# A change to a kernel

A Trainium2 kernel in Tile for eight cores. Each change is traced through the code before it is run; then its result is given, and at the end why.

## The inputs

From the reference program:

~~~python
kernel_name = 'mk_decoder_postln_d1_seqx_r8_a50914'
~~~

The reference program's inputs, by name, type and shape, before any split over the cores:

~~~text
x: bfloat16 [32, 128, 128]
ctx_1024: bfloat16 [32, 128, 128]
L0_attn_W_q: bfloat16 [128, 128]
L0_attn_W_k: bfloat16 [128, 128]
L0_attn_W_v: bfloat16 [128, 128]
L0_attn_W_o: bfloat16 [128, 128]
L0_attn_W_down_kv: bfloat16 [128, 32]
L0_attn_W_up_k: bfloat16 [32, 128]
L0_attn_W_up_v: bfloat16 [32, 128]
L0_xattn_Wv: bfloat16 [128, 128]
L0_xattn_bv: bfloat16 [128]
L0_xattn_Wo: bfloat16 [128, 128]
L0_xattn_bo: bfloat16 [128]
L0_ffn_ln_g: bfloat16 [128]
L0_ffn_ln_b: bfloat16 [128]
L0_ffn_router_w: bfloat16 [128, 8]
L0_ffn_eg: bfloat16 [8, 128]
L0_ffn_eb: bfloat16 [8, 128]
L0_ffn_W1: bfloat16 [8, 128, 512]
L0_ffn_b1: bfloat16 [8, 512]
L0_ffn_W2: bfloat16 [8, 128, 512]
L0_ffn_b2: bfloat16 [8, 512]
L0_ffn_Wo: bfloat16 [8, 512, 128]
L0_ffn_bo: bfloat16 [8, 128]
~~~

## The kernel

This version passes the check below. Parts that the changes do not touch are left out, as marked.

~~~python
import contextlib
import numpy as np
from concourse import mybir, bass, dve_ops
F32 = mybir.dt.float32
BF = mybir.dt.bfloat16
FH = mybir.dt.float16
I32 = mybir.dt.int32
U32 = mybir.dt.uint32
ALU = mybir.AluOpType
# ... lines 10 to 16 stand in the diff
    return {"x": (m, None, None), "ctx_1024": (m, None, None)}
def _pack(parts):
    off, cols, o = {}, [], 0
    for n, a in parts:
        a = np.asarray(a)
        full = np.zeros((128, a.shape[1]), a.dtype)
        full[: a.shape[0]] = a
        off[n] = (o, o + a.shape[1])
        cols.append(full)
        o += a.shape[1]
    return off, np.ascontiguousarray(np.concatenate(cols, axis=1))
def _consts():
# ... lines 29 to 35 left out
    for half in range(2):
        for hp in range(2):
# ... lines 38 to 42 left out
    tri8 = np.kron(np.eye(4), np.pad(np.triu(np.ones((8, 8)), 1), ((0, 24), (0, 24))))
    row0 = np.zeros((128, 128)); row0[0] = 1
# ... lines 45 to 76 left out
def kernel(tc, ins, outs):
    nc = tc.nc
    A = lambda n: ins["L0_attn_" + n]
    X = lambda n: ins["L0_xattn_" + n]
    Fi = lambda n: ins["L0_ffn_" + n]
    x, ctx, out = ins["x"], ins["ctx_1024"], outs[0]
    mm = nc.tensor.matmul
    V = nc.vector
    PO = nc.gpsimd
    tt, ts, stt = V.tensor_tensor, V.tensor_scalar, V.scalar_tensor_tensor
    act = nc.scalar.activation
    SC = float(1.0 / np.sqrt(128.0))
    def mmx(out, lhsT, rhs, start, stop, **k):
        mm(out, lhsT=lhsT, rhs=rhs, start=start, stop=stop, skip_group_check=True, **k)
    def bc(ap, shape):
        return ap.to_broadcast(shape)
    def row(ap):
        return ap.rearrange("p (o t) -> p o t", o=1)
    with tc.sbuf_pool(name="sb", bufs=1) as P1, tc.sbuf_pool(name="sb2", bufs=3) as P2, contextlib.ExitStack() as ctx_stack:
        def sb(shape, dt, name):
# ... lines 97 to 103 stand in the diff
        for nm, (off, arr), dt in (("e32", e32, F32), ("l32", l32, F32), ("l16", l16, FH)):
            dram = nc.inline_tensor(arr, name="c" + nm)
            t = sb(list(arr.shape), dt, "c" + nm)
# ... lines 107 to 109 left out
        def K(n, r0=0, r1=128):
            t, a, b = ctab[n]
            return t[r0:r1, a:b]
        xt = sb([128, 4, 128], BF, "xt")
        wk = sb([128, 128], BF, "wk"); wv = sb([128, 128], BF, "wv"); wq = sb([128, 128], BF, "wq")
        wd = sb([128, 32], BF, "wd"); wu = sb([64, 2, 128], BF, "wu"); wo = sb([128, 128], BF, "wo")
        ct = sb([128, 4, 128], BF, "ct"); xwv = sb([128, 128], BF, "xwv"); xwo = sb([128, 128], BF, "xwo")
        cols = sb([128, 3], BF, "cols"); rw = sb([128, 8], BF, "rw"); bor = sb([128, 128], BF, "bor")
# ... lines 118 to 123 stand in the diff
        S(out=wk[:], in_=A("W_k")[:, :])
        C(out=wv[:], in_=A("W_v")[:, :])
        S(out=xt[:], in_=x.rearrange("b s d -> s b d"))
# ... lines 127 to 129 left out
        S(out=wq[:], in_=A("W_q")[:, :])
        S(out=cq[0][0][:], in_=cq[0][1][:, :])
# ... lines 132 to 137 left out
        S(out=xwv[:], in_=X("Wv")[:, :])
        S(out=xwo[:], in_=X("Wo")[:, :])
# ... lines 140 to 146 left out
        epst = sb([128, 2], F32, "epst")
        V.memset(epst[:, 0:1], 1e-5)
        V.memset(epst[:, 1:2], 1e-10)
        S(out=bor[0:1, :], in_=X("bo").rearrange("(o p) -> o p", o=1))
        S(out=rw[:], in_=Fi("router_w")[:, :])
        S(out=eg8[:, 0, :], in_=Fi("eg")[:, :])
        S(out=eg8[:, 1, :], in_=Fi("eb")[:, :])
        S(out=b18[0:8, :], in_=Fi("b1")[:, :])
        S(out=b28[:], in_=Fi("b2")[:, :])
        S(out=bo8[0:8, :], in_=Fi("bo")[:, :])
        S(out=W1[:], in_=Fi("W1").rearrange("e d h -> d e h"))
        S(out=W2[:], in_=Fi("W2").rearrange("e d h -> d e h"))
        S(out=W3[:].rearrange("p e c d -> p (e c) d"), in_=Fi("Wo").rearrange("e (c p) d -> p (e c) d", p=128))
        stW = [[sb([128, 2, 512], BF, f"stA{k}"), sb([128, 4, 128], BF, f"stB{k}")] for k in range(NOVB)]
        ident = identh[:]
        vx = sb([128, 4, 16, 2, 9], FH, "vx")
        Mp = sb([128, 4, 128], FH, "Mp")
        PO.memset(Mp[:], 0.0)
# ... lines 165 to 176 stand in the diff
            ST = sb([128, 256], BF, "ST")
            V.tensor_copy(out=ST[:], in_=st_ps[:])
            xT_ps = psum([128, 512])
            for b in range(4):
                mmx(xT_ps[:, b * 128:(b + 1) * 128], xt[:, b, :], ident, b == 0, b == 3)
            mt_ps = psum([64, 128])
# ... lines 183 to 188 left out
            xT = sb([128, 512], BF, "xT")
# ... lines 190 to 203 left out
            for bh in range(2):
                sl = slice(256 * bh, 256 * bh + 256)
                mmx(k_ps[:, bh, 0:256], Ak[:], xT[:, sl], True, True)
            for bh in range(2):
                sl = slice(256 * bh, 256 * bh + 256)
                act(out=kT[:, sl], in_=k_ps[:, bh, 0:256], func=AF.Copy)
                for j in range(4):
                    (V if bh == 0 else PO).tensor_scalar(out=km[:, j, sl], in0=kT[:, sl], scalar1=K("mask")[:, j:j + 1], scalar2=None, op0=ALU.mult)
            av_ps = psum([128, 128])
            mmx(av_ps[:], MT[:], wu[:, 1, :], True, True)
            act(out=Av[:], in_=av_ps[:], func=AF.Copy)
            v_ps = psum([128, 4, 128])
            for b in range(4):
# ... lines 217 to 226 stand in the diff
                for j in range(4):
                    for k in range(2):
                        for b in range(2):
                            for h in range(2):
                                bb = 2 * bp + b
                                mmx(s2[64 * h:64 * h + 64, k, :].rearrange("p (b j t) -> p b j t", b=2, j=4)[:, b, j, :],
                                    km[32 * g:32 * g + 32, j, bb * 128 + 64 * h:bb * 128 + 64 * h + 64],
                                    qx[32 * g:32 * g + 32, bb, h, k, :], j == 0 and b == 0, j == 3 and b == 1, tile_position=(32 * g, 64 * h))
                pr = rot([128, 2, 2, 4, 64], FH, "pr")
                sd = rot([128, 512], FH, "sd")
                tt(out=sd[:].rearrange("p (q t) -> p q t", t=64), in0=s2[:, 0, :].rearrange("p (q t) -> p q t", t=64), in1=bc(row(K("dec")), [128, 8, 64]), op=ALU.mult)
                act(out=pr[:, 1].rearrange("p b j t -> p (b j t)"), in_=s2[:, 1, :], func=AF.Exp, scale=K("scol"))
                act(out=pr[:, 0].rearrange("p b j t -> p (b j t)"), in_=sd[:], func=AF.Exp, scale=SC)
                return pr
            def pv(bp, g, pr, o_ps):
                for b in range(2):
                    for jj in range(2):
                        pair = 2 * g + jj
                        for k in range(2):
                            for hp in range(2):
                                oo = o_ps[64 * hp:64 * hp + 64, b, pair]
# ... lines 248 to 265 stand in the diff
                oT = rot([128, 2, 128], FH, "oT")
# ... lines 267 to 295 stand in the diff
            def xat_a(bp):
                b0 = 2 * bp
                g_ps = psum([128, 2, 32])
                for b in range(2):
                    for g in range(4):
                        mmx(g_ps[32 * g:32 * g + 32, b, :], x1h[:, b0 + b, 32 * g:32 * g + 32], ct[:, b0 + b, 32 * g:32 * g + 32], b == 0, b == 1, tile_position=(0, 32 * g))
                bs = slice(b0, b0 + 2)
                stt(out=gm[:, bs, :], in0=g_ps[:], scalar=SC, in1=bc(row(K("neg")), [128, 2, 32]), op0=ALU.mult, op1=ALU.add)
                V.tensor_reduce(out=nmx[:, bs], in_=gm[:, bs, :], axis=AX.X, op=ALU.max, negate=True)
                for b in range(b0, b0 + 2):
                    act(out=pe[:, b, :], in_=gm[:, b, :], func=AF.Exp, bias=nmx[:, b:b + 1], accum_out=sm[:, b:b + 1])
            def xat_b(bp):
                b0 = 2 * bp
                bs = slice(b0, b0 + 2)
                V.reciprocal(out=rsm[:, bs, 0], in_=sm[:, bs])
                tt(out=bd[:, bs, :], in0=pe[:, bs, :], in1=bc(rsm[:, bs], [128, 2, 32]), op=ALU.mult)
                o1_ps = psum([128, 256])
                for b in range(2):
# ... lines 314 to 320 stand in the diff
            PO.tensor_scalar(out=GCr[:, 128:136], in0=rwf[:], scalar1=colf[:, 1:2], scalar2=None, op0=ALU.mult)
            PO.tensor_scalar(out=GCr[:, 0:128], in0=K("cent"), scalar1=colf[:, 1:2], scalar2=None, op0=ALU.mult)
            wT = sb([128, 2, 128], BF, "wT"); cT = sb([128, 512], BF, "cT"); vpT = sb([128, 512], FH, "vpT")
            GC = sb([128, 264], FH, "GC"); brow = sb([128, 8], F32, "brow"); egT = sb([128, 6, 8], F32, "egT"); B2x = sb([128, 8, 4, 128], BF, "B2x")
            rh = GC[:, 128:136]
            def prep(n):
# ... lines 327 to 344 left out
                if n == 3:
# ... lines 346 to 351 left out
                    V.tensor_copy(out=brow[:], in_=gc_ps[:, 264:272])
                    eg_ps = psum([128, 6, 8])
                    for w in range(2):
                        mmx(eg_ps[:, w, :], eg8[:, w, :], identh[0:8, 0:8], w == 0, False)
                    for c in range(4):
                        mmx(eg_ps[:, 2 + c, :], b28[:, c * 128:(c + 1) * 128], identh[0:8, 0:8], False, c == 3)
                    V.tensor_copy(out=egT[:], in_=eg_ps[:])
# ... lines 359 to 457 stand in the diff
            for j in range(3):
                mmx(R_ps[:, j + 1:4, :], K("ones"), bc(M[:, j:j + 1, :], [128, 3 - j, 8]), False, False)
# ... lines 460 to 489 stand in the diff
            Pst = sb([128, 8, 4, 128], FH, "Pst")
# ... lines 491 to 541 stand in the diff
                    tt(out=t3[:, :, c, :], in0=oh[:, :, c, :], in1=t2[:], op=ALU.mult)
                V.tensor_reduce(out=os_[:].rearrange("p a b -> p (a b)"), in_=t3[:].rearrange("p a b c -> p (a b) c"), axis=AX.X, op=ALU.add)
                PO.tensor_copy(out=Bx[:], in_=bc(B[:].rearrange("p (k o) -> p k o", o=1), [128, NOVB, 64]))
            def overflow_params():
                eo_ps = psum([128, 6, NOVB])
                for w in range(2):
                    mmx(eo_ps[:, w, :], eg8[:, w, :], B[0:8, :], w == 0, False)
# ... lines 549 to 551 left out
                for i in range(NOVT):
                    for hf in range(2):
                        PO.tensor_copy(out=B2o[:, i, :, 64 * hf:64 * hf + 64], in_=bc(egO[:, 2:6, 2 * i + hf:2 * i + hf + 1], [128, 4, 64]))
            def overflow_p(j):
                for c in range(2):
                    ts(out=Pov[c][:, j, :], in0=K("iov"), scalar1=os_[:, j, c:c + 1], scalar2=None, op0=ALU.is_equal)
# ... lines 558 to 569 stand in the diff
                    mmx(xg[:, 0:128], xh[:, j, :], Pj(t, j), j == 0, False)
                for j in range(4):
                    if t < 8:
                        mmx(xg[:, 128:129], Pj(t, j), gate[:, j, t:t + 1], False, j == 3)
                    else:
                        for c in range(2):
                            mmx(xg[:, 128:129], Pov[c][:, j, i * 128:(i + 1) * 128], g12h[:, j, c:c + 1], False, j == 3 and c == 1)
                xe = rot([128, 128], BF, "xe")
                if t < 8:
                    act(out=xe[:], in_=xg[:, 0:128], func=AF.Identity, scale=egT[:, 0, t:t + 1], bias=egT[:, 1, t:t + 1])
                else:
                    for hf in range(2):
                        k = 2 * i + hf
# ... lines 583 to 621 stand in the diff
                h = st[t]["h"]
                y = psum([128, 128])
                mmx(y[:], st[t]["sel"], bo8[:], True, False)
                for c in range(4):
                    if t < 8:
                        mmx(y[:], h[:, c, :], W3[:, t, c, :], False, c == 3)
                    else:
                        for hf in range(2):
                            mmx(y[64 * hf:64 * hf + 64, :], h[:, c, 64 * hf:64 * hf + 64], stW[2 * i + hf][1][:, c, :], False, c == 3, tile_position=(0, 64 * hf))
                ys = rot([128, 128], FH, "ys")
                ts(out=ys[:], in0=y[:], scalar1=1e4, scalar2=-1e4, op0=ALU.min, op1=ALU.max)
                st[t]["ys"] = ys
# ... lines 634 to 671 stand in the diff
        every = sb([128, 8, 4, 128], BF, "every")
        with tc.collective(replica_groups=[list(range(8))], shared_outs=[every[:]], sems=1) as cc:
            (recv,) = cc.sems
            n = cc.remote_dma_broadcast_einops(every[:], mine[:], remote_sem=recv, repeat="R p a b -> S p R a b")
            cc.wait_inc(recv, n, acquire=[every[:]])
        nc.sync.dma_start(out=out.rearrange("b s d -> (b s) d").rearrange("(r p j) d -> p r (j d)", r=8, j=4), in_=every[:].rearrange("p r j d -> p r (j d)"))
~~~

## The check

Each version is built for the chip and then run in the instruction-level simulator with its race detector on. The run must end, and the outputs must be finite and agree with the reference within bounds. A version can fail by a data race, a semaphore race, a deadlock, NaN or inf, wrong values, a read of memory that it has not written, or a refusal by the build. The simulator fills memory that was never written with NaN and refuses most reads of bytes that still belong to an earlier tile. Tile gives a tile its slot at its first write; tiles of one tag take their slots in the order in which the code first writes them, while other ready work may be reordered; a deadlock over slots is found when the kernel is built.

## Change 1, to the kernel above

~~~diff
--- before.py
+++ after.py
@@ -10,7 +10,7 @@
 AF = mybir.ActivationFunctionType
 AX = mybir.AxisListType
 ET = mybir.EngineType
-NOVT = 4
+NOVT = 3
 NOVB = 2 * NOVT
 def input_shard_spec():
     m = ("core_a", "core_b", "hbm")
@@ -97,7 +97,7 @@
             return P1.tile(shape, dt, name=name)
         def rot(shape, dt, name):
             return P2.tile(shape, dt, name=name)
-        nc.scalar.preload_act_table_set("natural_log_exp_and_others")
+        nc.scalar.preload_act_table_set("exp_and_others")
         e32, l32, l16 = _consts()
         ctab = {}
         cq = []
@@ -118,6 +118,8 @@
         eg8 = sb([8, 2, 128], BF, "eg8"); b18 = sb([128, 512], BF, "b18"); b28 = sb([8, 512], BF, "b28"); bo8 = sb([128, 128], BF, "bo8")
         W1 = sb([128, 8, 512], BF, "W1"); W2 = sb([128, 8, 512], BF, "W2"); W3 = sb([128, 8, 4, 128], BF, "W3")
         onesm = sb([128, 128], FH, "onesm"); identh = sb([128, 128], FH, "identh")
+        wt = sb([128, 512], FH, "wt")
+        V.memset(wt[:], 1.0)
         PO.memset(onesm[:], 1.0)
         PO.affine_select(out=identh[:], in_=onesm[:], pattern=[[-1, 128]], compare_op=ALU.is_equal, fill=0.0, base=0, channel_multiplier=1)
         S, C, G_ = nc.sync.dma_start, nc.scalar.dma_start, PO.dma_start
@@ -165,12 +167,17 @@
         for hv in range(2):
             PO.memset(vx[64 * hv:64 * hv + 64, :, :, hv, 8:9], 1.0)
             PO.memset(vx[64 * hv:64 * hv + 64, :, :, 1 - hv, 8:9], 0.0)
-        PP = ctx_stack.enter_context(tc.psum_pool(name="ps", bufs=1))
+        ps_stack = ctx_stack.enter_context(contextlib.ExitStack())
+        PP = ps_stack.enter_context(tc.psum_pool(name="ps", bufs=1))
         def psum(shape, dt=F32):
             return PP.tile(shape, dt, name="m", bufs=3)
         def psum2():
             return PP.tile([128, 2, 512], F32, name="s2", bufs=2)
         with tc.manual_schedule():
+            def warm(n, dst, start=False, w=None):
+                w = w or dst.shape[-1]
+                for _ in range(n):
+                    mmx(dst[:, 0:w], wt[:, 0:128], wt[:, 0:w], start, False)
             st_ps = psum([128, 256])
             mmx(st_ps[:, 0:128], wk[:], ident, True, False)
             mmx(st_ps[:, 128:256], wv[:], ident, False, True)
@@ -217,10 +224,9 @@
                 mmx(v_ps[:, b, :], xT[:, b * 128:(b + 1) * 128], Av[:], b == 0, b == 3)
             vv = v_ps[:].rearrange("p b (h d) -> p b h d", h=16)
             act(out=vx[:, :, :, 0, 0:8], in_=vv, func=AF.Copy, scale=K("mAB")[:, 0:1])
-            ts(out=vx[:, :, :, 1, 0:8], in0=vv, scalar1=K("mAB")[:, 1:2], scalar2=None, op0=ALU.mult)
             x1 = sb([128, 4, 128], F32, "x1"); x1h = sb([128, 4, 128], FH, "x1h")
             bl = sb([128, 4, 8, 2, 1], F32, "bl")
-            mv1 = sb([128, 4, 2], F32, "mv1"); lv1 = sb([128, 4], F32, "lv1"); rs1 = sb([128, 4], F32, "rs1"); nm1 = sb([128, 4], F32, "nm1")
+            mv1 = sb([128, 4, 2], F32, "mv1"); rs1 = sb([128, 4], F32, "rs1"); nm1 = sb([128, 4], F32, "nm1")
             WoX = sb([128, 4, 128], FH, "WoX")
             def scores(bp, g):
                 s2 = psum2()
@@ -248,18 +254,20 @@
                                 mmx(oo if k == 0 else oo[:, ::-1, :], pr[:, k, b, 2 * jj + hp, :],
                                     vx[:, 2 * bp + b, 2 * pair + hp].rearrange("p a c -> p (a c)"),
                                     g == 0 and b == 0 and jj == 0 and k == 0, g == 3 and b == 1 and jj == 1 and k == 1, tile_position=(0, 64 * hp))
-            z1t, oTt, opst = {}, {}, {}
+            z1t, oTt, ont = {}, {}, {}
             def fin_a(bp, o_ps):
                 bs = slice(2 * bp, 2 * bp + 2)
-                V.reciprocal(out=bl[:, bs], in_=o_ps[:, :, :, :, 8:9])
+                o_v = o_ps[:, 0:288].rearrange("p (b a h d) -> p b a h d", b=2, a=8, h=2)
+                V.reciprocal(out=bl[:, bs], in_=o_v[:, :, :, :, 8:9])
                 on = rot([128, 32, 8], FH, "on")
-                tt(out=on[:], in0=o_ps[:].rearrange("p b a h d -> p (b a h) d")[:, :, 0:8], in1=bc(bl[:, bs].rearrange("p b a h o -> p (b a h) o"), [128, 32, 8]), op=ALU.mult)
-                z1 = psum([128, 2, 128])
-                for b in range(2):
-                    mmx(z1[:, b, :], xT[:, (2 * bp + b) * 128:(2 * bp + b + 1) * 128], ident, b == 0, False)
-                z1t[bp] = (z1, on)
+                tt(out=on[:], in0=o_v.rearrange("p b a h d -> p (b a h) d")[:, :, 0:8], in1=bc(bl[:, bs].rearrange("p b a h o -> p (b a h) o"), [128, 32, 8]), op=ALU.mult)
+                ont[bp] = on
+            def fin_z(bp):
+                z1t[bp] = [psum([128, 128]) for _ in range(2)]
+                for b in range(2):
+                    mmx(z1t[bp][b][:], xT[:, (2 * bp + b) * 128:(2 * bp + b + 1) * 128], ident, True, False)
             def fin_b(bp):
-                on = z1t[bp][1]
+                on = ont[bp]
                 oT_ps = psum([128, 2, 128], FH)
                 for b in range(2):
                     nc.tensor.transpose(oT_ps[:, b, :], on[:, 16 * b:16 * b + 16].rearrange("p a b -> p (a b)"), ident)
@@ -267,29 +275,36 @@
                 act(out=oT[:], in_=oT_ps[:], func=AF.Copy)
                 oTt[bp] = oT
             def fin_c(bp):
-                z1, _ = z1t[bp]
-                oT = oTt[bp]
+                z1, oT = z1t[bp], oTt[bp]
                 bs = slice(2 * bp, 2 * bp + 2)
                 for b in range(2):
                     for hp in range(2):
                         for half in range(2):
-                            mmx(z1[64 * half:64 * half + 64, b, :], oT[:, b, 64 * hp:64 * hp + 64], WoX[:, 2 * half + hp, :], False, b == 1 and hp == 1, tile_position=(0, 64 * half))
-                for b in range(2):
-                    s6 = rot([128, 6], F32, "bnst")
-                    V.bn_stats(out=s6[:], in_=z1[:, b, :])
-                    V.bn_aggr(out=mv1[:, 2 * bp + b, :], in_=s6[:])
-                act(out=lv1[:, bs], in_=mv1[:, bs, 1], func=AF.Ln, bias=epst[:, 0:1])
-                act(out=rs1[:, bs], in_=lv1[:, bs], func=AF.Exp, scale=-0.5)
+                            mmx(z1[b][64 * half:64 * half + 64, :], oT[:, b, 64 * hp:64 * hp + 64], WoX[:, 2 * half + hp, :], False, hp == 1, tile_position=(0, 64 * half))
+                s6 = [rot([128, 6], F32, f"bnst{b}") for b in range(2)]
+                for b in range(2):
+                    V.bn_stats(out=s6[b][:], in_=z1[b][:])
+                for b in range(2):
+                    V.bn_aggr(out=mv1[:, 2 * bp + b, :], in_=s6[b][:])
+                PO.tensor_scalar(out=rs1[:, bs], in0=mv1[:, bs, 1], scalar1=1e-5, scalar2=-0.5, op0=ALU.add, op1=ALU.pow)
             def fin_d(bp):
-                z1, _ = z1t[bp]
+                z1 = z1t[bp]
                 bs = slice(2 * bp, 2 * bp + 2)
-                for b in range(2):
-                    bb = 2 * bp + b
-                    ts(out=x1h[:, bb, :], in0=z1[:, b, :], scalar1=mv1[:, bb, 0:1], scalar2=rs1[:, bb:bb + 1], op0=ALU.subtract, op1=ALU.mult)
+                b0 = 2 * bp
                 stt(out=nm1[:, bs], in0=mv1[:, bs, 0], scalar=-1.0, in1=rs1[:, bs], op0=ALU.mult, op1=ALU.mult)
-                for b in range(2):
-                    bb = 2 * bp + b
-                    act(out=x1[:, bb, :], in_=z1[:, b, :], func=AF.Identity, scale=rs1[:, bb:bb + 1], bias=nm1[:, bb:bb + 1])
+                def on_v(dst, b):
+                    ts(out=dst[:, b0 + b, :], in0=z1[b][:], scalar1=mv1[:, b0 + b, 0:1], scalar2=rs1[:, b0 + b:b0 + b + 1], op0=ALU.subtract, op1=ALU.mult)
+                def on_a(dst, b):
+                    act(out=dst[:, b0 + b, :], in_=z1[b][:], func=AF.Identity, scale=rs1[:, b0 + b:b0 + b + 1], bias=nm1[:, b0 + b:b0 + b + 1])
+                if bp == 0:
+                    on_v(x1, 0)
+                    on_v(x1, 1)
+                    PO.tensor_copy(out=x1h[:, 0:2, :], in_=x1[:, 0:2, :])
+                else:
+                    on_v(x1h, 0)
+                    on_a(x1h, 1)
+                    on_a(x1, 0)
+                    on_a(x1, 1)
             bd = sb([128, 4, 32], FH, "bd"); gm = sb([128, 4, 32], F32, "gm"); nmx = sb([128, 4], F32, "nmx")
             pe = sb([128, 4, 32], F32, "pe"); sm = sb([128, 4], F32, "sm"); rsm = sb([128, 4, 1], F32, "rsm")
             o1 = sb([128, 512], FH, "o1")
@@ -314,7 +329,7 @@
                     for g in range(4):
                         mmx(o1_ps[32 * g:32 * g + 32, b * 128:(b + 1) * 128], bd[32 * g:32 * g + 32, b0 + b, :],
                             vpT[32 * g:32 * g + 32, (b0 + b) * 128:(b0 + b + 1) * 128], b == 0, b == 1, tile_position=(32 * g, 32 * g))
-                act(out=o1[:, b0 * 128:b0 * 128 + 256], in_=o1_ps[:], func=AF.Copy)
+                V.tensor_copy(out=o1[:, b0 * 128:b0 * 128 + 256], in_=o1_ps[:])
             colf = sb([128, 3], F32, "colf"); rwf = sb([128, 8], F32, "rwf"); GCr = sb([128, 136], F32, "GCr"); rl = sb([128, 8], FH, "rl")
             PO.tensor_copy(out=colf[:], in_=cols[:])
             PO.tensor_copy(out=rwf[:], in_=rw[:])
@@ -359,99 +374,126 @@
                     for e in range(8):
                         PO.tensor_copy(out=B2x[:, e], in_=bc(egT[:, 2:6, e:e + 1], [128, 4, 128]))
             units = [(bp, g) for bp in range(2) for g in range(4)]
-            prs = {}
-            for n in range(9):
-                if n < 8:
-                    prs[n] = scores(*units[n])
+            prs = {0: scores(*units[0])}
+            ts(out=vx[:, :, :, 1, 0:8], in0=vv, scalar1=K("mAB")[:, 1:2], scalar2=None, op0=ALU.mult)
+            prs[1] = scores(*units[1])
+            dum = sb([128, 4], F32, "dum")
+            for n in range(8):
+                bp, g = units[n]
+                if g == 0:
+                    o_ps = PP.tile([128, 512], F32, name="o", bufs=1)
+                    o_v = o_ps[:, 0:288].rearrange("p (b a h d) -> p b a h d", b=2, a=8, h=2)
+                pv(bp, g, prs[n], o_v)
+                if n == 3:
+                    fin_a(0, o_ps)
                 if n == 5:
+                    fin_c(0)
+                if n == 7:
+                    fin_a(1, o_ps)
+                if n + 2 < 8:
+                    prs[n + 2] = scores(*units[n + 2])
+                if n in (0, 1, 2):
+                    prep(n)
+                if n == 3:
+                    fin_z(0)
+                if n == 4:
                     fin_b(0)
+                if n == 5:
+                    fin_d(0)
                 if n == 6:
-                    fin_d(0)
-                if n == 7:
-                    xat_b(0)
-                if n >= 1:
-                    bp, g = units[n - 1]
-                    if g == 0:
-                        o_ps = PP.tile([128, 2, 8, 2, 9], F32, name="o", bufs=1)
-                    pv(bp, g, prs[n - 1], o_ps)
-                    if n in (1, 2, 3, 4):
-                        prep(n - 1)
-                    if g == 3:
-                        fin_a(bp, o_ps)
-                    if n == 5:
-                        fin_c(0)
-                    if n == 6:
-                        xat_a(0)
+                    xat_a(0)
+                    z2 = psum2()
+                    for i in range(2):
+                        mmx(z2[:, i, 0:256], K("row0"), bc(row(bor[:]), [128, 2, 128]), True, False)
+            def resid(b0):
+                for j in range(4):
+                    for b in (b0, b0 + 1):
+                        mmx(z2[32 * b:32 * b + 32, j // 2, (j % 2) * 128:(j % 2) * 128 + 128], K("identf")[:, j::4], x1[:, b, :], False, False, tile_position=(0, 32 * b))
+            xat_b(0)
+            resid(0)
+            fin_z(1)
             fin_b(1)
             fin_c(1)
             fin_d(1)
-            z2 = psum2()
-            for i in range(2):
-                mmx(z2[:, i, 0:256], K("row0"), bc(row(bor[:]), [128, 2, 128]), True, False)
             xat_a(1)
-            def resid(b):
-                for j in range(4):
-                    mmx(z2[32 * b:32 * b + 32, j // 2, (j % 2) * 128:(j % 2) * 128 + 128], K("identf")[:, j::4], x1[:, b, :], False, False, tile_position=(0, 32 * b))
-            for j in range(4):
-                for b in range(4):
-                    mmx(z2[32 * b:32 * b + 32, j // 2, (j % 2) * 128:(j % 2) * 128 + 128], K("identf")[:, j::4], x1[:, b, :], False, False, tile_position=(0, 32 * b))
+            act(out=dum[:, 0:1], in_=sm[:, 3:4], func=AF.Silu)
+            prep(3)
             xat_b(1)
+            resid(2)
             for j in range(4):
                 mmx(z2[:, j // 2, (j % 2) * 128:(j % 2) * 128 + 128], o1[:, j::4], wT[:, 1, :], False, j % 2 == 1)
             z2s = sb([128, 4, 128], F32, "z2s")
-            for i in range(2):
-                act(out=z2s[:, 2 * i:2 * i + 2, :], in_=z2[:, i, 0:256], func=AF.Copy)
-            mv2 = sb([128, 4, 2], F32, "mv2"); lv2 = sb([128, 2, 4], F32, "lv2"); rs3 = sb([128, 4, 1], F32, "rs3"); rs2 = sb([128, 4], F32, "rs2")
-            sd3 = sb([128, 4], F32, "sd3"); rq3 = sb([128, 4], F32, "rq3")
+            mv2 = sb([128, 4, 2], F32, "mv2"); rs3 = sb([128, 4], F32, "rs3"); rs2 = sb([128, 4], F32, "rs2")
+            q3 = sb([128, 4], F32, "q3"); sd3 = sb([128, 4], F32, "sd3"); eq3 = sb([128, 4], F32, "eq3")
             nTh = sb([128, 512], FH, "nTh"); nTl = sb([128, 512], FH, "nTl")
-            xc_ps = PP.tile([128, 4, 128], F32, name="s2", bufs=2)
-            lg_ps = psum([128, 4, 8])
+            s6s = [rot([128, 6], F32, f"bnst{b}") for b in range(4)]
+            act(out=z2s[:, 0:2, :], in_=z2[:, 0, 0:256], func=AF.Copy)
+            for b in (2, 3):
+                V.bn_stats(out=s6s[b][:], in_=z2[:, 1, (b - 2) * 128:(b - 1) * 128])
+            act(out=z2s[:, 2:4, :], in_=z2[:, 1, 0:256], func=AF.Copy)
+            for b in (0, 1):
+                V.bn_stats(out=s6s[b][:], in_=z2s[:, b, :])
+            for b in (2, 3, 0, 1):
+                V.bn_aggr(out=mv2[:, b, :], in_=s6s[b][:])
+            ps_stack.close()
+            PQ = ctx_stack.enter_context(tc.psum_pool(name="pq", bufs=1))
+            def psum(shape, dt=F32):
+                return PQ.tile(shape, dt, name="m", bufs=3)
+            def psx(shape, dt=F32):
+                return PQ.tile(shape, dt, name="x", bufs=4)
+            acc = PQ.tile([128, 4, 128], F32, name="acc", bufs=1)
             nT_l = []
             for bp in range(2):
-                nT_ps = psum([128, 256])
+                nT_ps = psx([128, 256])
                 for b in range(2):
                     nc.tensor.transpose(nT_ps[:, b * 128:(b + 1) * 128], z2s[:, 2 * bp + b, :], K("identf"))
                 nT_l.append(nT_ps)
-            s6s = [rot([128, 6], F32, f"bnst{b}") for b in range(4)]
+                act(out=nTh[:, 256 * bp:256 * bp + 256], in_=nT_ps[:], func=AF.Copy)
+            PO.tensor_scalar(out=q3[:], in0=mv2[:, :, 1], scalar1=1.0 + 1e-5, scalar2=1e-10, op0=ALU.mult, op1=ALU.add)
+            PO.tensor_scalar(out=sd3[:], in0=q3[:], scalar1=0.5, scalar2=None, op0=ALU.pow)
+            PO.tensor_scalar(out=rs3[:], in0=q3[:], scalar1=-0.5, scalar2=None, op0=ALU.pow)
             for bp in range(2):
                 sl = slice(256 * bp, 256 * bp + 256)
-                act(out=nTh[:, sl], in_=nT_l[bp][:], func=AF.Copy)
-                for b in range(2 * bp, 2 * bp + 2):
-                    V.bn_stats(out=s6s[b][:], in_=z2s[:, b, :])
-                for b in range(2 * bp, 2 * bp + 2):
-                    V.bn_aggr(out=mv2[:, b, :], in_=s6s[b][:])
                 tt(out=nTl[:, sl], in0=nT_l[bp][:], in1=nTh[:, sl], op=ALU.subtract)
-            act(out=lv2[:, 0, :], in_=mv2[:, :, 1], func=AF.Ln, bias=epst[:, 1:2], scale=1.0 + 1e-5)
-            act(out=rs3[:, :, 0], in_=lv2[:, 0, :], func=AF.Exp, scale=-0.5)
-            act(out=sd3[:], in_=lv2[:, 0, :], func=AF.Exp, scale=0.5)
+            PO.tensor_scalar(out=rs2[:], in0=mv2[:, :, 1], scalar1=1e-5, scalar2=-0.5, op0=ALU.add, op1=ALU.pow)
+            PO.tensor_scalar(out=eq3[:], in0=q3[:], scalar1=1e-5, scalar2=None, op0=ALU.mult)
+            lg_ps = psum([128, 4, 8])
+            xc_ps = psx([128, 4, 128])
+            dg = sb([128, 4, 128], FH, "dg")
+            for b in range(4):
+                act(out=dg[:, b, :], in_=ident, func=AF.Copy, scale=sd3[:, b:b + 1])
             for b in range(4):
                 nh = nTh[:, b * 128:(b + 1) * 128]
                 mmx(lg_ps[:, b, :], nh, rh, b == 0, False)
                 mmx(lg_ps[:, b, :], nh, rl[:], False, False)
+                mmx(xc_ps[:, b, :], nh, GC[:, 0:128], b == 0, False)
             for b in range(4):
                 mmx(lg_ps[:, b, :], nTl[:, b * 128:(b + 1) * 128], rh, False, b == 3)
             for b in range(4):
-                mmx(xc_ps[:, b, :], nTh[:, b * 128:(b + 1) * 128], GC[:, 0:128], b == 0, False)
-            dg = sb([128, 4, 128], FH, "dg")
-            for b in range(4):
-                act(out=dg[:, b, :], in_=ident, func=AF.Copy, scale=sd3[:, b:b + 1])
                 mmx(xc_ps[:, b, :], dg[:, b, :], GC[:, 136:264], False, b == 3)
-            m8 = sb([128, 4, 8], F32, "m8"); i8 = sb([128, 4, 8], U32, "i8")
-            lg0 = sb([128, 4, 8], F32, "lg0"); lg = sb([128, 4, 8], F32, "lg")
-            tt(out=lg0[:], in0=lg_ps[:], in1=bc(rs3[:], [128, 4, 8]), op=ALU.mult)
-            tt(out=lg[:], in0=lg0[:], in1=bc(row(brow[:]), [128, 4, 8]), op=ALU.add)
+            x2 = sb([128, 4, 128], F32, "x2")
+            for b in range(4):
+                PO.tensor_scalar(out=x2[:, b, :], in0=z2s[:, b, :], scalar1=mv2[:, b, 0:1], scalar2=rs2[:, b:b + 1], op0=ALU.subtract, op1=ALU.mult)
+            vs = sb([128, 4], F32, "vs"); junk = sb([128, 4, 128], FH, "junk"); vt = sb([128, 4], F32, "vt")
+            for b in range(4):
+                act(out=junk[:, b, :], in_=xc_ps[:, b, :], func=AF.Square, accum_out=vs[:, b:b + 1])
+            m8 = sb([128, 4, 8], F32, "m8"); i8 = sb([128, 4, 8], U32, "i8"); lg = sb([128, 4, 8], F32, "lg")
+            for b in range(4):
+                stt(out=lg[:, b, :], in0=lg_ps[:, b, :], scalar=rs3[:, b:b + 1], in1=brow[:], op0=ALU.mult, op1=ALU.add)
             for b in range(4):
                 V.max(out=m8[:, b, :], in_=lg[:, b, :])
             for b in range(4):
                 V.max_index(out=i8[:, b, :], in_max=m8[:, b, :], in_values=lg[:, b, :])
-            dl = sb([128, 4], F32, "dl"); ex = sb([128, 4], F32, "ex")
-            tt(out=dl[:], in0=m8[:, :, 1], in1=m8[:, :, 0], op=ALU.subtract)
+            dl = sb([128, 4], F32, "dl"); ex = sb([128, 4], F32, "ex"); ee = sb([128, 4], F32, "ee")
             idf = sb([128, 4, 2], F32, "idf")
             V.tensor_copy(out=idf[:], in_=i8[:, :, 0:2])
+            tt(out=dl[:], in0=m8[:, :, 1], in1=m8[:, :, 0], op=ALU.subtract)
             oh = sb([128, 4, 2, 8], FH, "oh")
             tt(out=oh[:].rearrange("p a b c -> p (a b) c"), in0=bc(row(K("iota8")), [128, 8, 8]),
                in1=bc(idf[:].rearrange("p a (b o) -> p (a b) o", o=1), [128, 8, 8]), op=ALU.is_equal)
             M = sb([128, 4, 8], FH, "M")
+            PO.memset(ee[:], float(np.e))
+            PO.tensor_tensor(out=ex[:], in0=ee[:], in1=dl[:], op=ALU.pow)
             tt(out=M[:], in0=oh[:, :, 0, :], in1=oh[:, :, 1, :], op=ALU.add)
             R_ps = psum([128, 5, 8])
             mmx(R_ps[:, 0:4, :].rearrange("p j e -> p (j e)"), K("tri"), M[:].rearrange("p j e -> p (j e)"), True, False)
@@ -460,30 +502,18 @@
             V.tensor_copy(out=Mp[:, :, 0:8], in_=M[:])
             for j in range(4):
                 mmx(R_ps[:, 4, 0:1], Mp[:, j], K("ones")[:, 0:1], False, j == 3)
-            vs = sb([128, 4], F32, "vs"); junk = sb([128, 4, 128], FH, "junk"); vt = sb([128, 4], F32, "vt")
-            act(out=rq3[:], in_=lv2[:, 0, :], func=AF.Exp, scale=-1.0)
-            for b in range(4):
-                act(out=junk[:, b, :], in_=xc_ps[:, b, :], func=AF.Square, accum_out=vs[:, b:b + 1])
-            act(out=lv2[:, 1, :], in_=mv2[:, :, 1], func=AF.Ln, bias=epst[:, 0:1])
-            act(out=rs2[:], in_=lv2[:, 1, :], func=AF.Exp, scale=-0.5)
-            PO.tensor_tensor(out=vt[:], in0=vs[:], in1=rq3[:], op=ALU.mult)
-            r4 = sb([128, 4], F32, "r4"); lv4 = sb([128, 4], F32, "lv4"); r40 = sb([128, 4], F32, "r40")
-            act(out=lv4[:], in_=vt[:], func=AF.Ln, scale=1.0 / 128, bias=epst[:, 0:1])
-            act(out=r40[:], in_=lv4[:], func=AF.Exp, scale=-0.5)
-            PO.tensor_tensor(out=r4[:], in0=r40[:], in1=rs3[:, :, 0], op=ALU.mult)
-            act(out=ex[:], in_=dl[:], func=AF.Exp)
+            e1 = sb([128, 4], F32, "e1"); g12 = sb([128, 4, 2], F32, "g12"); r4 = sb([128, 4], F32, "r4")
+            ts(out=e1[:], in0=ex[:], scalar1=1.0, scalar2=None, op0=ALU.add)
+            stt(out=vt[:], in0=vs[:], scalar=1.0 / 128, in1=eq3[:], op0=ALU.mult, op1=ALU.add)
+            V.reciprocal(out=g12[:, :, 0], in_=e1[:])
+            PO.tensor_scalar(out=r4[:], in0=vt[:], scalar1=-0.5, scalar2=None, op0=ALU.pow)
             xh = sb([128, 4, 128], BF, "xh")
             for b in range(4):
                 act(out=xh[:, b, :], in_=xc_ps[:, b, :], func=AF.Copy, scale=r4[:, b:b + 1])
-            dum = sb([128, 4], F32, "dum")
-            act(out=dum[:, 0:1], in_=ex[:, 0:1], func=AF.Silu, bias=r40[:, 0:1], scale=rs2[:, 0:1])
-            x2 = sb([128, 4, 128], F32, "x2")
-            for b in range(4):
-                PO.tensor_scalar(out=x2[:, b, :], in0=z2s[:, b, :], scalar1=mv2[:, b, 0:1], scalar2=rs2[:, b:b + 1], op0=ALU.subtract, op1=ALU.mult)
-            acc = PP.tile([128, 4, 128], F32, name="o", bufs=1)
             R = sb([128, 4, 8], F32, "R")
             sv = sb([128, 4, 8], F32, "sv")
             stt(out=sv[:], in0=R_ps[:, 0:4, :], scalar=1.0, in1=M[:], op0=ALU.add, op1=ALU.mult)
+            tt(out=g12[:, :, 1], in0=g12[:, :, 0], in1=ex[:], op=ALU.mult)
             cnt = sb([128, 1], F32, "cnt")
             V.tensor_copy(out=cnt[:], in_=R_ps[:, 4, 0:1])
             V.tensor_copy(out=R[:], in_=R_ps[:, 0:4, :])
@@ -491,51 +521,48 @@
             def build_p(e, eng):
                 for j in range(4):
                     eng.tensor_scalar(out=Pst[:, e, j, :], in0=K("iota"), scalar1=sv[:, j, e:e + 1], scalar2=None, op0=ALU.is_equal)
-            nb6 = sb([128, 6], F32, "nb6"); nov = sb([128, 1], FH, "nov"); novf = sb([128, 1], F32, "novf")
-            ts(out=nb6[:], in0=K("thr"), scalar1=cnt[:], scalar2=None, op0=ALU.is_lt)
-            V.tensor_reduce(out=novf[:], in_=nb6[:], axis=AX.X, op=ALU.add)
-            V.tensor_copy(out=nov[:], in_=novf[:])
             build_p(0, V)
-            build_p(2, PO)
-            ob_ps = psum([128, 40])
-            mmx(ob_ps[:, 0:1], K("tri8"), nov[:], True, True)
-            e1 = sb([128, 4], F32, "e1"); g12 = sb([128, 4, 2], F32, "g12")
-            ts(out=e1[:], in0=ex[:], scalar1=1.0, scalar2=None, op0=ALU.add)
-            V.reciprocal(out=g12[:, :, 0], in_=e1[:])
-            tt(out=g12[:, :, 1], in0=g12[:, :, 0], in1=ex[:], op=ALU.mult)
             g12h = sb([128, 4, 2], FH, "g12h")
             ge = sb([128, 4, 2, 8], FH, "ge"); gate = sb([128, 4, 8], FH, "gate")
             tt(out=ge[:].rearrange("p a b c -> p (a b) c"), in0=oh[:].rearrange("p a b c -> p (a b) c"),
                in1=bc(g12[:].rearrange("p a (b o) -> p (a b) o", o=1), [128, 8, 8]), op=ALU.mult)
+            V.tensor_copy(out=g12h[:], in_=g12[:])
             tt(out=gate[:], in0=ge[:, :, 0, :], in1=ge[:, :, 1, :], op=ALU.add)
-            V.tensor_copy(out=g12h[:], in_=g12[:])
+            build_p(1, V)
+            build_p(2, PO)
+            nb6 = sb([128, 6], F32, "nb6"); nov = sb([128, 1], FH, "nov"); novf = sb([128, 1], F32, "novf")
             ob = sb([128, 1], F32, "ob"); oe = sb([128, 1], F32, "oe"); obh = sb([128, 1], FH, "obh")
-            V.tensor_copy(out=ob[:], in_=ob_ps[:, 0:1])
-            tt(out=oe[:], in0=ob[:], in1=novf[:], op=ALU.add)
-            V.tensor_copy(out=obh[:], in_=ob[:])
             B1 = sb([128, NOVB], F32, "B1"); B = sb([128, NOVB], FH, "B")
-            ts(out=B1[:], in0=K("kio"), scalar1=oe[:], scalar2=None, op0=ALU.is_lt)
-            stt(out=B[:], in0=K("kio"), scalar=ob[:], in1=B1[:], op0=ALU.is_ge, op1=ALU.mult)
-            eb_ps = psum([128, 64])
-            mmx(eb_ps[:, 16:24], bc(obh[0:8], [8, 128]), identh[0:8, 0:8], True, False)
-            mmx(eb_ps[0:1, 0:NOVB], K("pid8"), B[:], False, True)
-            build_p(1, V)
-            eid = sb([1, NOVB], I32, "eid")
-            V.tensor_copy(out=eid[:], in_=eb_ps[0:1, 0:NOVB])
-            _, evs = nc.values_load_multi_w_load_instructions(eid[0:1, 0:NOVB], engines=[ET.SP], min_val=0, max_val=7)
-            for k in range(NOVB):
-                ev = evs[k]
-                S(out=stW[k][0][:, 0, :], in_=Fi("W1")[bass.ds(ev, 1)].rearrange("o d h -> d (o h)"))
-                S(out=stW[k][0][:, 1, :], in_=Fi("W2")[bass.ds(ev, 1)].rearrange("o d h -> d (o h)"))
-                S(out=stW[k][1][:], in_=Fi("Wo")[bass.ds(ev, 1)].rearrange("o (c p) d -> p (o c) d", p=128))
-            build_p(4, PO)
-            t1 = sb([128, 4, 8], F32, "t1"); t2 = sb([128, 4, 8], F32, "t2"); obb = sb([128, 8], F32, "obb")
+            eid = sb([1, NOVB], I32, "eid"); obb = sb([128, 8], F32, "obb")
+            def overflow_a():
+                ts(out=nb6[:], in0=K("thr"), scalar1=cnt[:], scalar2=None, op0=ALU.is_lt)
+                V.tensor_reduce(out=novf[:], in_=nb6[:], axis=AX.X, op=ALU.add)
+                V.tensor_copy(out=nov[:], in_=novf[:])
+                ob_ps = psum([128, 40])
+                mmx(ob_ps[:, 0:1], K("tri8"), nov[:], True, True)
+                V.tensor_copy(out=ob[:], in_=ob_ps[:, 0:1])
+            def overflow_b():
+                V.tensor_copy(out=obh[:], in_=ob[:])
+                tt(out=oe[:], in0=ob[:], in1=novf[:], op=ALU.add)
+                ts(out=B1[:], in0=K("kio"), scalar1=oe[:], scalar2=None, op0=ALU.is_lt)
+                stt(out=B[:], in0=K("kio"), scalar=ob[:], in1=B1[:], op0=ALU.is_ge, op1=ALU.mult)
+                eb_ps = psum([128, 64])
+                mmx(eb_ps[:, 16:24], bc(obh[0:8], [8, 128]), identh[0:8, 0:8], True, False)
+                mmx(eb_ps[0:1, 0:NOVB], K("pid8"), B[:], False, True)
+                V.tensor_copy(out=eid[:], in_=eb_ps[0:1, 0:NOVB])
+                ts(out=obb[:], in0=eb_ps[:, 16:24], scalar1=64.0, scalar2=-127.0, op0=ALU.mult, op1=ALU.add)
+                _, evs = nc.values_load_multi_w_load_instructions(eid[0:1, 0:NOVB], engines=[ET.SP], min_val=0, max_val=7)
+                for k in range(NOVB):
+                    ev = evs[k]
+                    S(out=stW[k][0][:, 0, :], in_=Fi("W1")[bass.ds(ev, 1)].rearrange("o d h -> d (o h)"))
+                    S(out=stW[k][0][:, 1, :], in_=Fi("W2")[bass.ds(ev, 1)].rearrange("o d h -> d (o h)"))
+                    S(out=stW[k][1][:], in_=Fi("Wo")[bass.ds(ev, 1)].rearrange("o (c p) d -> p (o c) d", p=128))
+            t1 = sb([128, 4, 8], F32, "t1"); t2 = sb([128, 4, 8], F32, "t2")
             t3 = sb([128, 4, 2, 8], F32, "t3"); os_ = sb([128, 4, 2], F32, "os")
             Bx = sb([128, NOVB, 64], FH, "Bx")
             egO = sb([128, 6, NOVB], F32, "egO")
             B2o = sb([128, NOVT, 4, 128], BF, "B2o")
             def overflow_slots():
-                ts(out=obb[:], in0=eb_ps[:, 16:24], scalar1=64.0, scalar2=-127.0, op0=ALU.mult, op1=ALU.add)
                 tt(out=t1[:], in0=R[:], in1=bc(row(obb[:]), [128, 4, 8]), op=ALU.add)
                 stt(out=t2[:], in0=R[:], scalar=127.5, in1=t1[:], op0=ALU.is_gt, op1=ALU.mult)
                 for c in range(2):
@@ -558,12 +585,11 @@
                 PO.tensor_tensor(out=Pov[2][:, j, :], in0=Pov[0][:, j, :], in1=Pov[1][:, j, :], op=ALU.add)
             NS = 64 * NOVB
             Pov = [sb([128, 4, NS], FH, f"Pov{c}") for c in range(3)]
-            mmx(acc[:].rearrange("p j d -> p (j d)"), K("identf"), x2[:].rearrange("p j d -> p (j d)"), True, False)
             NT = 8 + NOVT
             st = [dict() for _ in range(NT)]
             def Pj(t, j):
                 return Pst[:, t, j, :] if t < 8 else Pov[2][:, j, (t - 8) * 128:(t - 7) * 128]
-            def stage_a(t):
+            def gather(t):
                 i = t - 8
                 xg = psum([128, 132])
                 for j in range(4):
@@ -583,39 +609,44 @@
                         act(out=xe[:, 64 * hf:64 * hf + 64], in_=xg[:, 64 * hf:64 * hf + 64], func=AF.Identity, scale=egO[:, 0, k:k + 1], bias=egO[:, 1, k:k + 1])
                 gs = rot([128, 1], F32, "gs")
                 act(out=gs[:], in_=xg[:, 128:129], func=AF.Copy)
+                st[t].update(xe=xe, gs=gs)
+            def scat(t):
                 pt = psum([128, 4, 128], FH)
                 for j in range(4):
                     nc.tensor.transpose(pt[:, j, :], Pj(t, j), ident)
-                G = rot([128, 4, 128], FH, "G")
-                act(out=G[:], in_=pt[:], func=AF.Copy, scale=gs[:])
-                st[t].update(xe=xe, G=G)
+                st[t]["pt"] = pt
+            def g_op(t):
+                G = P2.tile([128, 4, 128], FH, name="G", bufs=4)
+                act(out=G[:], in_=st[t]["pt"][:], func=AF.Copy, scale=st[t]["gs"][:])
+                st[t]["G"] = G
             def w_mm(t, w):
                 i = t - 8
                 xe = st[t]["xe"]
                 if w == 1:
-                    st[t]["xx"] = psum2()
                     st[t]["sel"] = bc(K("id8")[:, t:t + 1], [128, 128]) if t < 8 else Bx[:, 2 * i:2 * i + 2].rearrange("p a b -> p (a b)")
-                xx, sel = st[t]["xx"], st[t]["sel"]
+                xx, sel = psx([128, 512]), st[t]["sel"]
+                st[t][f"x{w}"] = xx
                 for c in range(4):
                     cs = slice(c * 128, c * 128 + 128)
                     if w == 0:
-                        mmx(xx[:, w, cs], b18[:, cs], sel, c == 0, False)
+                        mmx(xx[:, cs], b18[:, cs], sel, c == 0, False)
                     if t < 8:
-                        mmx(xx[:, w, cs], (W1, W2)[w][:, t, cs], xe[:], w == 1 and c == 0, c == 3)
+                        mmx(xx[:, cs], (W1, W2)[w][:, t, cs], xe[:], w == 1 and c == 0, c == 3)
                     else:
                         for hf in range(2):
-                            mmx(xx[:, w, c * 128 + 64 * hf:c * 128 + 64 * hf + 64], stW[2 * i + hf][0][:, w, cs], xe[:, 64 * hf:64 * hf + 64], w == 1 and c == 0 and hf == 0, c == 3 and hf == 1)
+                            mmx(xx[:, c * 128 + 64 * hf:c * 128 + 64 * hf + 64], stW[2 * i + hf][0][:, w, cs], xe[:, 64 * hf:64 * hf + 64], w == 1 and c == 0 and hf == 0, c == 3 and hf == 1)
             def u_op(t):
-                xx = st[t]["xx"]
                 u = rot([128, 512], FH, "u")
                 b2 = (B2x[:, t] if t < 8 else B2o[:, t - 8]).rearrange("p a b -> p (a b)")
-                V.custom_op(dve_ops.TENSOR_ADD_SAT, out=u[:], in0=xx[:, 1, :], in1=b2, s0=20.0, s1=-20.0)
+                V.custom_op(dve_ops.TENSOR_ADD_SAT, out=u[:], in0=st[t]["x1"][:], in1=b2, s0=20.0, s1=-20.0)
+                st[t]["u"] = u
+            def s_op(t):
                 sl_ = rot([128, 512], FH, "s")
-                act(out=sl_[:], in_=u[:], func=AF.Silu)
+                act(out=sl_[:], in_=st[t]["u"][:], func=AF.Silu)
                 st[t]["s"] = sl_
             def h_op(t):
                 h = rot([128, 4, 128], FH, "h")
-                V.custom_op(dve_ops.TENSOR_MUL_SAT, out=h[:].rearrange("p a b -> p (a b)"), in0=st[t]["xx"][:, 0, :], in1=st[t]["s"][:], s0=1e4, s1=-1e4)
+                V.custom_op(dve_ops.TENSOR_MUL_SAT, out=h[:].rearrange("p a b -> p (a b)"), in0=st[t]["x0"][:], in1=st[t]["s"][:], s0=1e4, s1=-1e4)
                 st[t]["h"] = h
             def wo_mm(t):
                 i = t - 8
@@ -634,38 +665,48 @@
             def comb(t):
                 for j in range(4):
                     mmx(acc[:, j, :], st[t]["G"][:, j, :], st[t]["ys"][:], False, t == NT - 1 and j == 3)
-            for step in range(NT + 3):
-                t = step
-                if 0 <= t - 2 < NT:
-                    wo_mm(t - 2)
-                if 0 <= t - 1 < NT:
+            for t in range(NT + 3):
+                a, b, c, d = t < NT, 0 <= t - 1 < NT, 0 <= t - 2 < NT, 0 <= t - 3
+                if b:
                     w_mm(t - 1, 1)
                     u_op(t - 1)
+                if a:
+                    gather(t)
+                if b:
+                    s_op(t - 1)
                     w_mm(t - 1, 0)
-                if t < NT:
-                    stage_a(t)
+                if a:
+                    scat(t)
+                    g_op(t)
+                if t == 1:
+                    mmx(acc[:].rearrange("p j d -> p (j d)"), K("identf"), x2[:].rearrange("p j d -> p (j d)"), True, False)
+                if t == 0:
+                    overflow_a()
+                if t == 1:
+                    overflow_b()
+                if d:
+                    comb(t - 3)
                 if t + 2 in (3, 5, 7):
                     build_p(t + 2, V)
-                if t == 0:
+                if t in (0, 2):
+                    build_p(t + 4, PO)
+                if t == 2:
                     overflow_slots()
-                if t == 2:
-                    build_p(6, PO)
-                if t == 3:
+                if t == 4:
                     overflow_params()
-                if 2 <= t < 6:
-                    overflow_p(t - 2)
-                if 0 <= t - 1 < NT:
+                if t in (3, 4, 5, 6):
+                    overflow_p(t - 3)
+                if b:
                     h_op(t - 1)
-                if 0 <= t - 2 < NT:
-                    comb(t - 2)
-            act(out=dum[:, 1:2], in_=st[NT - 1]["s"][:, 0:1], func=AF.Sqrt, bias=epst[:, 0:1], scale=0.0)
-            mv5 = sb([128, 4, 2], F32, "mv5"); sd5 = sb([128, 4], F32, "sd5"); rs5 = sb([128, 4], F32, "rs5")
-            for b in range(4):
-                s6 = rot([128, 6], F32, "bnst")
-                V.bn_stats(out=s6[:], in_=acc[:, b, :])
-                V.bn_aggr(out=mv5[:, b, :], in_=s6[:])
-            act(out=sd5[:], in_=mv5[:, :, 1], func=AF.Sqrt, bias=epst[:, 0:1])
-            V.reciprocal(out=rs5[:], in_=sd5[:])
+                if c:
+                    wo_mm(t - 2)
+            mv5 = sb([128, 4, 2], F32, "mv5"); rs5 = sb([128, 4], F32, "rs5")
+            s6 = [rot([128, 6], F32, f"bnst{b}") for b in range(4)]
+            for b in range(4):
+                V.bn_stats(out=s6[b][:], in_=acc[:, b, :])
+            for b in range(4):
+                V.bn_aggr(out=mv5[:, b, :], in_=s6[b][:])
+            PO.tensor_scalar(out=rs5[:], in0=mv5[:, :, 1], scalar1=1e-5, scalar2=-0.5, op0=ALU.add, op1=ALU.pow)
             mine = sb([128, 4, 128], BF, "mine")
             for b in range(4):
                 ts(out=mine[:, b, :], in0=acc[:, b, :], scalar1=mv5[:, b, 0:1], scalar2=rs5[:, b:b + 1], op0=ALU.subtract, op1=ALU.mult)
~~~

### Trace

1. Hunks in the diff's order.
 - `NOVT = 3`: NOVB falls from 8 to 6. It sizes stW, Pov, Bx, B, B1, eid, egO, B2o and NT.
 - The preloaded ScalarE table set changes to exp_and_others.
 - `wt` is added and memset; `warm` is defined.
 - PSUM pool "ps" moves into a nested stack and is closed before a new pool "pq" (tags m×3, x×4, acc×1).
 - The second half of vx is written later.
 - fin_a/fin_z/fin_b/fin_c/fin_d: z1 becomes two "m" tiles; Ln/Exp becomes PO `pow`.
 - o1 is evacuated on V. The units loop is rescheduled, and prep(3) and z2 move.
 - Second norm, router, gates and overflow code are reordered.
 - The expert pipeline deepens: G has 4 buffers, comb lags by 3, x0/x1 are separate banks.
 - The last norm uses `pow` on PO.

2. PSUM space. Pool "ps": m takes 3 banks, s2 takes 2×2, o takes 1: 8 banks. Pool "pq": 3+4+1 = 8. The close comes after the last bn_stats and ACT read of z2. No old tile is read later: lg_ps, xc_ps, acc and nT_ps all come from PQ. `def psum` rebinds the kernel's local name, so closures such as overflow_params take the new pool. Reused banks are ordered by Tile's dependencies. The fit is exact.

3. SBUF. stW loses 2×(2048+1024) = 6144 bytes per partition and Pov loses 3×4×128×2 = 3072. wt adds 1024, the fourth G adds 1024, and the other new tiles are small. There is no net growth.

4. Moved vx write: `ts(out=vx[:, :, :, 1, 0:8], in0=vv, ...)` stands after scores(0). Does v_ps keep its slot? In PSUM scores writes only s2 tiles, so no "m" tile is first written in between. Closed.

5. Units loop and s2/pr slots. scores(0) and scores(1) precede n=0. At n=0 pv(0) is issued, then scores(2) needs the s2 slot whose readers (V mult, ACT Exp) belong to scores(0). At n=5 scores(7) is the last, and at n=6 z2 takes the slot of unit 6, already read. Tag o has one buffer: fin_a(0) at n=3 reads it before pv(4) writes the next tile. o_v covers 2·8·2·9 = 288 columns of the 512, and every read stays inside 0:288. The first matmul per hp starts the bank on its two quadrants. No cycle.

6. "m" slots with z1 held. fin_z(0) at n=3 takes two tiles, and fin_b(0) at n=4 takes the third and reads it at once. fin_c(0) and fin_d(0) finish z1 at n=5. g_ps at n=6 and o1_ps take slots whose reads precede. Then fin_z(1) takes two, oT_ps one; after fin_d(1) come g_ps and prep(3). No tile waits for a reader issued after it. Closed against deadlock.

7. z1 contents. `mmx(z1t[bp][b][:], ..., ident, True, False)` starts each bank over all 128 partitions. fin_c adds with start False, and hp==1 stops both halves. The PSUM page's rule that first_mm clears bank × quadrants is met, since each b now has its own bank.

8. x1/x1h. For bp 0, V writes both x1 blocks and PO copies them SBUF to SBUF to x1h. For bp 1, x1h block 2 is on V, the others on ACT. Both blocks of each pair, in both tensors, are written before that pair's xat_a/resid. V and ACT reading the same z1 bank are serialized by Tile's bank tracking.

9. Does moving prep(3) behind xat_b(0) starve a reader? Its printed body writes brow, egT and B2x; lines 327 to 344 and 346 to 351 are left out. brow is read in the router, rh and GC in lg/xc, B2x in u_op(0): all later. WoX and vpT, needed by fin_c and xat_b(0), and wT, read by the o1 matmuls, are written in unseen lines; nothing printed places them in n == 3.

10. z2. Row0 matmuls start both banks at n=6. resid(0) runs after fin_d(0), resid(2) after fin_d(1), all with start False. Together they cover b=0..3, and the o1 matmuls end it after xat_b(1). `z2[:, 1, (b-2)*128:...]` is z2s block b for b=2,3, so the statistics match.

11. Algebra. q3 = var(1+1e-5)+1e-10, as the old Ln argument. Old r4 was (vs/(128·q3)+1e-5)^-0.5 · q3^-0.5, equal to (vs/128+1e-5·q3)^-0.5; eq3 = 1e-5·q3. sd3 and rs3 are q3^±0.5. ex = e^dl through ee. All pow bases are positive, so no NaN. The PO operands (mv1, mv2, mv5, q3, vt, dl) are SBUF, so no GpSimd access to PSUM. Whether PO accepts pow in tensor_tensor the Trainium skill does not say; this stays a small residual risk.

12. Tables. The Silu dummy stands after the last Exp in xat_a(1); later functions are Copy, Identity, Square and Silu. The ScalarE page says a load is placed before every activation that needs one, and no Ln remains printed, so the preload name affects only time.

13. "x" slots. nT 0, nT 1, xc 2; w_mm(0,1) gets 3, w_mm(0,0) gets 0, w_mm(1,1) gets 1, w_mm(1,0) gets 2 after xh read xc. w_mm(2,1) reuses 3 after u_op(0), w_mm(2,0) at step 3 reuses 0 after h_op(0) at step 1. xg, pt, ob_ps, eb_ps, y and eo_ps are each read by the next few ops in the same step. Closed.

14. Pipeline order. G(t) is written in step t and read by comb(t) in step t+3, after g_op(t+3): four live tiles, four buffers. G(4) comes in step 4, after comb(0) in step 3. ys(t) is written at t+2 and read at t+3. h(t) is written at t+1 and read at t+2. acc starts at t=1, before comb(0). With NT = 11, t=13 is last and runs comb(10), the stop.

15. Selection matrices. Built: 0,1,2 before; 4 at t=0; 3 at t=1; 6 at t=2; 5 at t=3; 7 at t=5. Gathers 3..7 come later or two steps on. overflow_b at t=1, slots at t=2, overflow_p at t=3..6, params at t=4; gather(8) is at t=8. stW loads issue at t=1 for use at t=9. gate and g12h precede gather(0).

16. Are six 64-row blocks enough? 512 tokens × 2 = 1024 assignments over 8 experts of capacity 128. Near balance, a few experts overflow by less than 64, needing about four blocks; a strongly skewed router needing seven would lose rows and give wrong values. The drawn counts are not printed. kio and iov widths also sit in left-out constants; B1 and Pov need them to follow NOVB.

17. Loop names `a, b, c, d` become booleans, but later loops rebind b and the nested functions bind their own. Harmless.

18. Weighing. No certain fault appears. The riskiest new access is G's reuse across the longer comb lag, closed by `name="G", bufs=4`. The remaining doubts are the smaller overflow capacity (wrong values) and legality of pow on PO. The forecast is a pass.

Verdict before the run: it passes the check (chance of passing: 77 in 100).

### Result

The version was refused by the build.

~~~text
AssertionError: tensor_scalar on nc.gpsimd: op0=add and op1=pow must each be one of bypass, add, subtract, mult, max, min, is_equal, is_gt, is_ge, is_le, is_lt, the Pool engine's TENSOR_SCALAR op set (neuron-cc: NCC_IXCG966 "Instruction engine check failed (Pool)"; a bit-vector op pair is a Vector-engine-only form there, NCC_IBIR766). not_equal and the bit-vector ops run on nc.vector.tensor_scalar; divide, pow, mod and abs_max on neither engine's tensor_scalar
~~~

## Why change 1 failed

Another version passed the same check. Against the failing version (the hunks that bear on the fault; 4 others are left out):

~~~diff
--- before.py
+++ after.py
@@ -120,6 +120,9 @@
         onesm = sb([128, 128], FH, "onesm"); identh = sb([128, 128], FH, "identh")
         wt = sb([128, 512], FH, "wt")
         V.memset(wt[:], 1.0)
+        pwt = sb([128, 12], F32, "pwt")
+        for i, v in enumerate((0.5, -0.5, float(np.e))):
+            V.memset(pwt[:, 4 * i:4 * i + 4], v)
         PO.memset(onesm[:], 1.0)
         PO.affine_select(out=identh[:], in_=onesm[:], pattern=[[-1, 128]], compare_op=ALU.is_equal, fill=0.0, base=0, channel_multiplier=1)
         S, C, G_ = nc.sync.dma_start, nc.scalar.dma_start, PO.dma_start
@@ -226,7 +229,7 @@
             act(out=vx[:, :, :, 0, 0:8], in_=vv, func=AF.Copy, scale=K("mAB")[:, 0:1])
             x1 = sb([128, 4, 128], F32, "x1"); x1h = sb([128, 4, 128], FH, "x1h")
             bl = sb([128, 4, 8, 2, 1], F32, "bl")
-            mv1 = sb([128, 4, 2], F32, "mv1"); rs1 = sb([128, 4], F32, "rs1"); nm1 = sb([128, 4], F32, "nm1")
+            mv1 = sb([128, 4, 2], F32, "mv1"); lv1 = sb([128, 4], F32, "lv1"); rs1 = sb([128, 4], F32, "rs1"); nm1 = sb([128, 4], F32, "nm1")
             WoX = sb([128, 4, 128], FH, "WoX")
             def scores(bp, g):
                 s2 = psum2()
@@ -286,7 +289,8 @@
                     V.bn_stats(out=s6[b][:], in_=z1[b][:])
                 for b in range(2):
                     V.bn_aggr(out=mv1[:, 2 * bp + b, :], in_=s6[b][:])
-                PO.tensor_scalar(out=rs1[:, bs], in0=mv1[:, bs, 1], scalar1=1e-5, scalar2=-0.5, op0=ALU.add, op1=ALU.pow)
+                act(out=lv1[:, bs], in_=mv1[:, bs, 1], func=AF.Ln, bias=epst[:, 0:1])
+                act(out=rs1[:, bs], in_=lv1[:, bs], func=AF.Exp, scale=-0.5)
             def fin_d(bp):
                 z1 = z1t[bp]
                 bs = slice(2 * bp, 2 * bp + 2)
@@ -424,7 +428,7 @@
                 mmx(z2[:, j // 2, (j % 2) * 128:(j % 2) * 128 + 128], o1[:, j::4], wT[:, 1, :], False, j % 2 == 1)
             z2s = sb([128, 4, 128], F32, "z2s")
             mv2 = sb([128, 4, 2], F32, "mv2"); rs3 = sb([128, 4], F32, "rs3"); rs2 = sb([128, 4], F32, "rs2")
-            q3 = sb([128, 4], F32, "q3"); sd3 = sb([128, 4], F32, "sd3"); eq3 = sb([128, 4], F32, "eq3")
+            q3 = sb([128, 4], F32, "q3"); sd3 = sb([128, 4], F32, "sd3"); eq3 = sb([128, 4], F32, "eq3"); ve2 = sb([128, 4], F32, "ve2"); ve5 = sb([128, 4], F32, "ve5")
             nTh = sb([128, 512], FH, "nTh"); nTl = sb([128, 512], FH, "nTl")
             s6s = [rot([128, 6], F32, f"bnst{b}") for b in range(4)]
             act(out=z2s[:, 0:2, :], in_=z2[:, 0, 0:256], func=AF.Copy)
@@ -449,13 +453,14 @@
                     nc.tensor.transpose(nT_ps[:, b * 128:(b + 1) * 128], z2s[:, 2 * bp + b, :], K("identf"))
                 nT_l.append(nT_ps)
                 act(out=nTh[:, 256 * bp:256 * bp + 256], in_=nT_ps[:], func=AF.Copy)
-            PO.tensor_scalar(out=q3[:], in0=mv2[:, :, 1], scalar1=1.0 + 1e-5, scalar2=1e-10, op0=ALU.mult, op1=ALU.add)
-            PO.tensor_scalar(out=sd3[:], in0=q3[:], scalar1=0.5, scalar2=None, op0=ALU.pow)
-            PO.tensor_scalar(out=rs3[:], in0=q3[:], scalar1=-0.5, scalar2=None, op0=ALU.pow)
+            ts(out=q3[:], in0=mv2[:, :, 1], scalar1=1.0 + 1e-5, scalar2=1e-10, op0=ALU.mult, op1=ALU.add)
+            ts(out=ve2[:], in0=mv2[:, :, 1], scalar1=1e-5, scalar2=None, op0=ALU.add)
+            PO.tensor_tensor(out=sd3[:], in0=q3[:], in1=pwt[:, 0:4], op=ALU.pow)
+            PO.tensor_tensor(out=rs3[:], in0=q3[:], in1=pwt[:, 4:8], op=ALU.pow)
+            PO.tensor_tensor(out=rs2[:], in0=ve2[:], in1=pwt[:, 4:8], op=ALU.pow)
             for bp in range(2):
                 sl = slice(256 * bp, 256 * bp + 256)
                 tt(out=nTl[:, sl], in0=nT_l[bp][:], in1=nTh[:, sl], op=ALU.subtract)
-            PO.tensor_scalar(out=rs2[:], in0=mv2[:, :, 1], scalar1=1e-5, scalar2=-0.5, op0=ALU.add, op1=ALU.pow)
             PO.tensor_scalar(out=eq3[:], in0=q3[:], scalar1=1e-5, scalar2=None, op0=ALU.mult)
             lg_ps = psum([128, 4, 8])
             xc_ps = psx([128, 4, 128])
@@ -506,7 +510,7 @@
             ts(out=e1[:], in0=ex[:], scalar1=1.0, scalar2=None, op0=ALU.add)
             stt(out=vt[:], in0=vs[:], scalar=1.0 / 128, in1=eq3[:], op0=ALU.mult, op1=ALU.add)
             V.reciprocal(out=g12[:, :, 0], in_=e1[:])
-            PO.tensor_scalar(out=r4[:], in0=vt[:], scalar1=-0.5, scalar2=None, op0=ALU.pow)
+            PO.tensor_tensor(out=r4[:], in0=vt[:], in1=pwt[:, 4:8], op=ALU.pow)
             xh = sb([128, 4, 128], BF, "xh")
             for b in range(4):
                 act(out=xh[:, b, :], in_=xc_ps[:, b, :], func=AF.Copy, scale=r4[:, b:b + 1])
@@ -706,7 +710,8 @@
                 V.bn_stats(out=s6[b][:], in_=acc[:, b, :])
             for b in range(4):
                 V.bn_aggr(out=mv5[:, b, :], in_=s6[b][:])
-            PO.tensor_scalar(out=rs5[:], in0=mv5[:, :, 1], scalar1=1e-5, scalar2=-0.5, op0=ALU.add, op1=ALU.pow)
+            ts(out=ve5[:], in0=mv5[:, :, 1], scalar1=1e-5, scalar2=None, op0=ALU.add)
+            PO.tensor_tensor(out=rs5[:], in0=ve5[:], in1=pwt[:, 4:8], op=ALU.pow)
             mine = sb([128, 4, 128], BF, "mine")
             for b in range(4):
                 ts(out=mine[:, b, :], in0=acc[:, b, :], scalar1=mv5[:, b, 0:1], scalar2=rs5[:, b:b + 1], op0=ALU.subtract, op1=ALU.mult)
~~~

The message names a `tensor_scalar` on `nc.gpsimd` with `op0=add` and `op1=pow`. Three lines have that pair: `rs1` in `fin_c`, `rs2` after `nTl`, and `rs5` at the end. The message does not say which. The first that the code reaches is likely the `rs1` line, since `fin_c(0)` is called at `n == 5` in the units loop.

The deciding rule comes from the message: each op of a Pool `tensor_scalar` must be in a listed set, and `pow` is not in it. By that rule three more lines would be refused: `sd3`, `rs3` and `r4`, each with `op0=ALU.pow` and no second op. No run shows them.

The repair removes all six. `rs1` returns to `AF.Ln` and `AF.Exp` with `scale=-0.5`, through `lv1`. The other five become `PO.tensor_tensor(..., op=ALU.pow)` with the exponents stored in `pwt`; the added `1e-5` moves to `ts` lines writing `ve2` and `ve5`. This cures the fault: the same powers are computed in an accepted form. The five printed Pool `tensor_tensor` lines with `pow` stand in the version that passed, so the build accepts that form; the failing version's `ex` line already used it. Moving `q3` to `ts` was not needed for this rule, because `mult` and `add` are in the set.

On a chip. The build refuses this version, so no program exists and nothing reaches a chip.

The trace in hindsight. Step 11 went wrong. It checked the algebra, then wrote "Whether PO accepts pow in tensor_tensor the Trainium skill does not say; this stays a small residual risk." It asked about the one form that passes. The six `PO.tensor_scalar` lines with `ALU.pow` got checks on bases, exponents and memory, but none on op legality in that instruction. Step 18 repeats "legality of pow on PO" without separating the two instructions, and still forecasts a pass. The printed code shows `op1=ALU.pow` and `op0=ALU.pow` on lines the diff adds. In the printed lines the old Pool `tensor_scalar` calls use only `mult`, `subtract` and, through `build_p`, `is_equal`, so nothing printed vouched for `pow` there; with the checker's rule known, this settles the case.

Step 16 raised six overflow blocks as a possible source of wrong values. The refusal came before any values were computed, and the printed hunks do not show `NOVT` in the passing version, so nothing printed settles whether six would suffice.

To carry over. When a change moves arithmetic to `PO.tensor_scalar`, check `op0` and `op1` of each new line against the Pool op set for that instruction. A `pow` accepted in `PO.tensor_tensor` does not make it legal in `PO.tensor_scalar`.
